# A change to a kernel

A Trainium2 kernel in raw Bass. Each change is traced through the code before it is run; then its result is given, and at the end why.

## The inputs

From the reference program:

~~~python
kernel_name = 'mk_macaron_d1_jaxref_r4_c71fda'
_drawn_inputs = setup_inputs
def setup_inputs(seed: int=0):
    np.random.seed(seed)
    _w = jnp.asarray
    def _L0_attn_setup():
        import jax, jax.numpy as jnp
        import numpy as np
        D_MODEL = 256
        key = jax.random.key(seed)
        kx, kq, kk, kv, ko = jax.random.split(key, 5)
        s = 1.0 / np.sqrt(D_MODEL)
        return {'x': jax.random.normal(kx, (4, 1024, D_MODEL), dtype=jnp.float32), 'W_q': jax.random.normal(kq, (D_MODEL, D_MODEL), dtype=jnp.float32) * s, 'W_k': jax.random.normal(kk, (D_MODEL, D_MODEL), dtype=jnp.float32) * s, 'W_v': jax.random.normal(kv, (D_MODEL, D_MODEL), dtype=jnp.float32) * s, 'W_o': jax.random.normal(ko, (D_MODEL, D_MODEL), dtype=jnp.float32) * s}
    _L0_attn_in = _L0_attn_setup()
    def _L0_ffn_setup():
        import jax, jax.numpy as jnp
        import numpy as np
        B, S, H, FF, E = (4, 1024, 256, 1024, 8)
        EPS = 1e-05
        key = jax.random.key(seed)
        ks = jax.random.split(key, 8)
        std = 0.02
        return {'x': jax.random.normal(ks[0], (B, S, H), jnp.float32), 'norm_weight': jnp.ones((H,), jnp.float32), 'router_w': jax.random.normal(ks[1], (E, H), jnp.float32) * std, 'router_b': jnp.zeros((E,), jnp.float32), 'fc1_w': jax.random.normal(ks[2], (E, FF, H), jnp.float32) * std, 'fc1_b': jnp.zeros((E, FF), jnp.float32), 'fc2_w': jax.random.normal(ks[3], (E, H, FF), jnp.float32) * std, 'fc2_b': jnp.zeros((E, H), jnp.float32)}
    _L0_ffn_in = _L0_ffn_setup()
    _d = {'L0_attn_x': _L0_attn_in['x'], 'L0_attn_W_q': _L0_attn_in['W_q'], 'L0_attn_W_k': _L0_attn_in['W_k'], 'L0_attn_W_v': _L0_attn_in['W_v'], 'L0_attn_W_o': _L0_attn_in['W_o'], 'L0_ffn_norm_weight': _L0_ffn_in['norm_weight'], 'L0_ffn_router_w': _L0_ffn_in['router_w'], 'L0_ffn_router_b': _L0_ffn_in['router_b'], 'L0_ffn_fc1_w': _L0_ffn_in['fc1_w'], 'L0_ffn_fc1_b': _L0_ffn_in['fc1_b'], 'L0_ffn_fc2_w': _L0_ffn_in['fc2_w'], 'L0_ffn_fc2_b': _L0_ffn_in['fc2_b']}
    _x0 = _d['L0_attn_x']
    _d['L0_attn_x'] = jax.random.normal(jax.random.fold_in(jax.random.key(seed), 1), (32, 512, 256), dtype=_x0.dtype)
    del _x0
    return _d
def setup_inputs(seed=0):
    import zlib
    import numpy as np
    out = dict(_drawn_inputs(seed))
    spreads = {'L0_ffn_norm_weight': (1.0, 0.2),
     'L0_ffn_router_b': (0.0, 0.525),
     'L0_ffn_fc1_b': (0.0, 0.276),
     'L0_ffn_fc2_b': (0.0, 0.1)}
    factors = {}
    for name, (base, spread) in spreads.items():
        noise = np.random.default_rng([zlib.crc32(name.encode()), seed]).standard_normal(out[name].shape)
        drawn = base * np.exp(spread * noise) if base else spread * noise
        out[name] = jnp.asarray(drawn.astype(out[name].dtype))
    for name, factor in factors.items():
        out[name] = (out[name] * factor).astype(out[name].dtype)
    return out
~~~

## The kernel

This version passes the check below. Parts that the changes do not touch are left out, as marked.

~~~python
from contextlib import ExitStack
import concourse.bass as bass
from concourse import mybir
from concourse.alu_op_type import AluOpType as ALU
F32 = mybir.dt.float32
F16 = mybir.dt.float16
BF16 = mybir.dt.bfloat16
I32 = mybir.dt.int32
U32 = mybir.dt.uint32
U8 = mybir.dt.uint8
I16 = mybir.dt.int16
ACT = mybir.ActivationFunctionType
AX = mybir.AxisListType
class Steps:
    def __init__(self, engine, sem):
        self.engine, self.sem, self.n = engine, sem, 0
    def done(self, instruction):
        instruction.then_inc(self.sem, 1)
        self.n = self.n + 1
    def sync(self):
        self.engine.wait_ge(self.sem, self.n)
    def link(self, instruction):
        self.done(instruction)
        self.sync()
# ... lines 25 to 31 stand in the diff
    NE, _, FF = fc1_t.shape
    CAP = T // NE
    NT = T // P
    KD = D // P
    KF = FF // P
    TG = S // P
    NG = T // S
    NC = CAP // S
    SLOTS = CAP // P
    FC1 = (2, 3, 7)
    EPS = 1e-5
    WS = 64.0
# ... lines 44 to 46 left out
    BITS = 30
    ROUNDS = ((BITS - 16) // 2, 4, 4)
# ... lines 49 to 53 left out
    RING = 4
    WIDE = 8
# ... lines 56 to 58 left out
    outf = out.rearrange("b s d -> (b s) d")
    x1_d = nc.dram_tensor("x1_d", [T, D], F32).ap()
    z_d = nc.dram_tensor("z_d", [T, D], F32).ap()
    gate_d = nc.dram_tensor("gate_d", [NE * T, 1], F32).ap()
    def group(d, g):
        return d.rearrange("(g j p) d -> g p j d", p=P, j=TG)[g]
# ... lines 65 to 67 left out
    with ctx:
        def sb(name, shape, dt, stack=ctx):
            return stack.enter_context(nc.sbuf_tensor(name, shape, dt))
        def sem(name):
            return ctx.enter_context(nc.semaphore(name))
# ... lines 73 to 75 left out
        ones = sb("ones", [P, P], F32)
        before = sb("before", [P, P], F32)
# ... lines 78 to 92 left out
        rb = sb("rb", [P, NE], F32)
# ... lines 94 to 96 left out
        rws = sb("rws", [P, KD, NE], F32)
# ... lines 98 to 100 left out
        g_l = sb("g_l", [P, KD, D], F16)
        m_h = sb("m_h", [P, KD, D], F16)
        m_l = sb("m_l", [P, KD, D], F16)
        logits = sb("logits", [P, NT, NE], F32)
# ... lines 105 to 111 stand in the diff
        w2_st = sb("w2_st", [P, KF, D], F32, ffn)
        b2_st = sb("b2_st", [P, D], F32, ffn)
        w1_h = sb("w1_h", [P, 2, KD, FF], F16, ffn)
# ... lines 115 to 171 left out
        keys = [sb("key_1", [P, NE * P], F16, rout), sb("key_2", [P, NE * P], F16, rout)]
        byte = sb("byte", [P, 2, NE * P], F16, rout)
        thr_m = sb("thr_m", [P, P], F32, rout)
# ... lines 175 to 198 stand in the diff
        rinv = sb("rinv", [P, TG], F32, att)
        att.close()
        ps = [ctx.enter_context(nc.psum_tensor(f"ps{i}", [P, 2, 512], F32)) for i in range(4)]
        def bank(i):
            return ps[i // 2][:, i % 2, :]
        s_phase = sem("s_phase")
        s_pool, s_dve, s_act = sem("s_pool"), sem("s_dve"), sem("s_act")
        s_const, s_small, s_split = sem("s_const"), sem("s_small"), sem("s_split")
        s_wst = sem("s_wst")
        s_gm, s_gmh = sem("s_gm"), sem("s_gmh")
        s_in = [sem(f"s_in{i}") for i in range(WIDE)]
        s_mv, s_scale, s_z = sem("s_mv"), sem("s_scale"), sem("s_z")
        s_zst = [sem("s_zst0"), sem("s_zst1")]
        s_x2st = [sem("s_x2st0"), sem("s_x2st1")]
        s_tp, s_th, s_tl = sem("s_tp"), sem("s_th"), sem("s_tl")
        s_lg, s_lge = sem("s_lg"), sem("s_lge")
# ... lines 215 to 235 left out
        s_ptp, s_pth, s_ptl = sem("s_ptp"), sem("s_pth"), sem("s_ptl")
        s_o, s_x2 = sem("s_o"), sem("s_x2")
# ... lines 238 to 249 stand in the diff
        ENGINES = 5
        def stage_end(engine, k):
# ... lines 252 to 254 left out
        def _(sp):
            steps = Steps(sp, None)
            for dst, src in ((nw[:, :], norm_w), (rb[:, :], router_b.rearrange("(a e) -> a e", a=1).broadcast_to([P, NE])),
                             (b1[:, :, :], fc1_b),
                             (rw[:, :, :], router_t.rearrange("(k p) e -> p k e", p=P))):
                sp.dma_start(dst, src).then_inc(s_small, 16)
            def attention_weights():
# ... lines 262 to 268 stand in the diff
                    g = WIDE * i + u
                    wait(sp, s_z, g - WIDE + 1)
                    sp.dma_start(xin[:, u], packed(xf, g)).then_inc(s_in[u], 16)
                    if on(g - LEAD):
                        z_out(g - LEAD, (u - LEAD) % 2)
            def z_out(g, v):
                sp.wait_ge(s_z, g + 1)
                sp.dma_start(packed(z_d, g), zz[:, v]).then_inc(s_zst[v], 16)
# ... lines 277 to 282 left out
            sp.dma_start(x1_d.rearrange("(a b) d -> a (b d)", b=8), xf.rearrange("(a b) d -> a (b d)", b=8)).then_inc(s_copy, 16)
            for u in range(2):
                sp.wait_ge(s_zst[u], 16 * (NG // 2))
            stage_end(sp, 1)
            def ffn_loads(layer):
                N0, E0 = layer * NC * NE, layer * NE
                LAST = NC * NE
                def w1_in(E):
                    wait(sp, s_w1, KD * E)
                    sp.dma_start(w1_st[:, :, :], fc1_t[E - E0].rearrange("(k p) f -> p k f", p=P)).then_inc(s_w1d, 16)
                def w2_in(E):
                    wait(sp, s_w2, 4 * E)
                    wait(sp, s_b2, E)
                    sp.dma_start(w2_st[:, :, :], fc2_t[E - E0].rearrange("(k p) d -> p k d", p=P)).then_inc(s_w2d, 16)
                    sp.dma_start(b2_st[:, :], fc2_b[E - E0].rearrange("(a d) -> a d", a=1).broadcast_to([P, D])).then_inc(s_b2d, 16)
                def columns(n):
                    wait(sp, s_h, KF * (n - 1))
                    for t in range(TG):
                        sp.wait_ge(s_xsl, TG * n + t + 1)
                        sp.dma_start_transpose(xt[:, n % 2, :, :, t * P:(t + 1) * P].rearrange("p h k s -> p (h k) s"),
                                               xs[:, t].rearrange("p h d -> p (h d)")).then_inc(s_xt[n % 2], 16)
# ... lines 304 to 306 left out
                sp.wait_ge(s_gate, layer + 1)
                sp.dma_start(gate_d.rearrange("(e t p) a -> t e (p a)", e=NE, p=P), gate[:, :, :]).then_inc(s_gate_d, 16)
# ... lines 309 to 319 left out
                            w2_in(ahead)
            ffn_loads(0)
# ... lines 322 to 344 stand in the diff
                    columns(zc[:, z % 3], zr, s_zc)
            x_in(0)
# ... lines 347 to 349 left out
            for u in range(2):
                sp.wait_ge(s_x2st[u], 16 * (NG // 2))
                sp.wait_ge(s_zst[u], 16 * NG)
# ... lines 353 to 356 left out
        def _(pool):
            steps = Steps(pool, s_pool)
# ... lines 359 to 378 left out
            pool.tensor_copy(one_two_three[:, :], iota_i[:, 1:4]).then_inc(s_const, 1)
            pool.iota(slot_row[:, :], pattern=[[1, SLOTS * P]], base=0, channel_multiplier=0, allow_small_or_imprecise_dtypes=True)
# ... lines 381 to 387 stand in the diff
                steps.link(pool.tensor_tensor(a, v, eps[:, 0:n, :], ALU.add))
                steps.link(pool.tensor_tensor(r, a, minus_half[:, 0:n, :], ALU.pow))
                steps.link(pool.tensor_tensor(q, v, r, ALU.mult))
# ... lines 391 to 403 stand in the diff
            def gate_sums(layer):
                pool.wait_ge(s_mask, layer + 1)
                steps.link(pool.tensor_tensor(gate[:, :, :], mask[:, :, :], p_r[:, :, :], ALU.mult))
# ... lines 407 to 411 left out
                pool.tensor_tensor(gsum[:, 0, :], gsum[:, 0, :], gsum[:, 1, :], ALU.add).then_inc(s_gsum, 1)
            def gates(layer):
                pool.wait_ge(s_ginv, layer + 1)
                pool.tensor_tensor(gate[:, :, :], gate[:, :, :], ginv[:, :].unsqueeze(1).broadcast_to([P, NE, P]), ALU.mult).then_inc(s_gate, 1)
            def ffn_rows(layer, rows, acc):
# ... lines 417 to 436 left out
                def scatter(n):
                    E, c = divmod(n, NC)
                    for t in range(TG):
# ... lines 440 to 443 left out
                        pool.indirect_dma_start(acc, bass.IndirectOffsetOnAxis(ap=tok[:, E % 2, k:k + 1].bitcast(U32), axis=0),
                                                ys[:, n % 2, t, :], None, compute_op=ALU.add).then_inc(s_sc[n % 2], 16)
# ... lines 446 to 460 left out
                pool.sem_inc(s_phase, 1)
            gate_sums(0)
# ... lines 463 to 483 stand in the diff
            gate_sums(1)
            ffn_rows(1, z_d, outf)
            pool.wait_ge(s_phase, ENGINES * 4)
        @block.scalar
        def _(act):
            steps = Steps(act, s_act)
            def copy(dst, src, **kw):
                return act.activation(dst, src, ACT.Copy, **kw)
# ... lines 492 to 496 left out
            copy(nbias[:, 0:1], nws[:, 0:1]).then_inc(s_split, 1)
            def attention_weights():
                act.wait_ge(s_gm, 1)
                for n, dst in enumerate((g_h, m_h)):
                    for k in range(KD):
                        last = copy(dst[:, k, :], bank(4 + n)[:, k * D:(k + 1) * D], scale=WS)
                last.then_inc(s_gmh, 1)
            def th(g, u):
                for k in range(KD):
                    act.wait_ge(s_tp, KD * g + (k + 1))
                    if k == 0:
                        wait(act, s_lg, g - 1)
                    copy(zt_h[:, u, k, :], ps[u][:, k, :]).then_inc(s_th, 1)
# ... lines 510 to 513 left out
            def scan_turns(i):
                for w in range(WIDE // 2):
                    act.wait_ge(s_scale, (WIDE // 2) * i + (w + 1))
                    for v in range(2):
                        g = WIDE * i + (2 * w + v)
                        wait(act, s_tp, KD * (g - 1))
                        wait(act, s_zst[v], 8 * WIDE * i + 16 * w)
                        normalise(zz[:, v], xin[:, 2 * w + v], (2 * w + v) % RING).then_inc(s_z, 1)
# ... lines 522 to 529 left out
            def route(layer):
# ... lines 531 to 535 left out
                for i in range(SEARCH):
                    part = (i >= ROUNDS[0]) + (i >= ROUNDS[0] + ROUNDS[1])
# ... lines 538 to 550 left out
            def ffn(layer):
# ... lines 552 to 558 left out
                def gelu(n, f):
# ... lines 560 to 564 left out
                    act.activation(hf[:, f % HF, :], bank(FC1[f % 3]), ACT.Gelu, bias=b1[:, e, f:f + 1],
                                   scale=1.0 / WS).then_inc(s_gelu, 1)
                    act.wait_ge(s_gelu, KF * n + f + 1)
                    copy(hid_h[:, n % 2, f, :], hf[:, f % HF, :], scale=HS).then_inc(s_hh, 1)
                def w1_hi(E, k):
# ... lines 570 to 572 left out
                    copy(w1_h[:, E % 2, k, :], w1_st[:, k, :], scale=nws[:, k:k + 1]).then_inc(s_w1h, 1)
                def w2_hi(E, h):
# ... lines 575 to 577 left out
                    part = slice(h * KF // 4, (h + 1) * KF // 4)
                    copy(w2_h[:, E % 2, part, :], w2_st[:, part, :], scale=WS).then_inc(s_w2h, 1)
                def y_out(n, t):
# ... lines 581 to 586 left out
                    copy(ys[:, n % 2, t, :], yb[:, t, :], scale=weight[:, E % 2, k:k + 1]).then_inc(s_ys, 1)
# ... lines 588 to 607 left out
                            if c == 2:
                                w2_hi(ahead, t)
# ... lines 610 to 629 stand in the diff
                    if q == 0:
                        wait(act, s_x2, TG * (a - 1))
# ... lines 632 to 645 stand in the diff
                    hi_half(s_u, f, u_h, s_uh, 0)
                if on(a):
                    pth(a, 0)
                    pth(a, 1)
# ... lines 650 to 664 stand in the diff
                    act.wait_ge(s_z, z + (NG + 1))
                    wait(act, s_zc, 16 * TG * z)
                    copy(zr[:, :, 0, :], zz[:, z % 2]).then_inc(s_zrh, 1)
# ... lines 668 to 674 stand in the diff
            route(1)
            ffn(1)
            stage_end(act, 4)
        @block.vector
        def _(dve):
            steps = Steps(dve, s_dve)
# ... lines 681 to 687 left out
            for k in range(KD):
                link(dve.tensor_tensor(rw_l[:, k, :], rws[:, k, :], rw_h[:, k, :], ALU.subtract))
            def attention_weights():
                dve.wait_ge(s_gmh, 1)
# ... lines 692 to 700 stand in the diff
                    last = dve.bn_aggr(mv[:, turn, t, :], bst[:, turn, t, :])
                return last
            def tl(g, u):
                for k in range(KD):
                    dve.wait_ge(s_th, KD * g + (k + 1))
                    dve.tensor_tensor(zt_l[:, u, k, :], ps[u][:, k, :], zt_h[:, u, k, :], ALU.subtract).then_inc(s_tl, 1)
            def group_logits(g, b, earlier=0):
                dve.wait_ge(s_lg, g + (earlier + 1))
                dve.scalar_tensor_tensor(logits[:, bass.ds(g * TG, TG), :], bank(b)[:, 0:TG * NE].rearrange("p (t e) -> p t e", t=TG), 1.0 / WS,
                                         rb[:, :].unsqueeze(1).broadcast_to([P, TG, NE]), ALU.mult, ALU.add).then_inc(s_lge, 1)
            def scan_turns(i):
                for w in range(WIDE // 2):
                    g = WIDE * i + 2 * w
                    wait(dve, s_scale, (WIDE // 2) * i + (w - 1))
                    for v in range(2):
                        dve.wait_ge(s_in[2 * w + v], 16 * i + 16)
                        last = stats(xin[:, 2 * w + v], (2 * w + v) % RING)
                    last.then_inc(s_mv, 1)
                    for v in range(2):
                        if on(g + v - 6):
                            group_logits(g + v - 6, 6 + v)
                        if on(g + v - 4):
# ... lines 723 to 728 stand in the diff
                if g < NG + 4:
                    tl(g - 4, g % 2)
            stage_end(dve, 1)
            def route(layer):
                by_tile = logits[:, :, :]
                mx, inv = rowv[:, 0, :], rowv[:, 1, :]
# ... lines 735 to 740 stand in the diff
                link(dve.tensor_reduce(mx, by_tile, AX.X, ALU.add))
                link(dve.reciprocal(inv, mx))
                dve.tensor_tensor(by_tile, by_tile, over_e(inv), ALU.mult).then_inc(s_route, 1)
# ... lines 744 to 749 left out
                for part in range(3):
                    floor = 0.0 if part == 0 else MARK
                    step = float(1 << (BITS - 2)) if part == 0 else 64.0
# ... lines 753 to 755 left out
                    dve.memset(cut[:, rounds % 2:rounds % 2 + 1], 0.5 - (floor + 3.0 * step) / whole).then_inc(s_cut, 1)
# ... lines 757 to 761 left out
                    for i in range(ROUNDS[part]):
# ... lines 763 to 778 left out
                        if not final:
                            dve.scalar_tensor_tensor(cut[:, rounds % 2:rounds % 2 + 1], cut_unit[:, :], passed[:, :], next_cut[:, :],
                                                     ALU.mult, ALU.add).then_inc(s_cut, 1)
# ... lines 782 to 784 left out
                    if part < 2:
                        at = found_f[:, :]
                        if part == 0:
                            link(dve.tensor_copy(thr[:, :], at))
                            at = thr[:, :].bitcast(F32)
# ... lines 790 to 839 left out
            def count_slots(E, q):
# ... lines 841 to 846 left out
                part = slice(q * (SLOTS // NC), (q + 1) * (SLOTS // NC))
# ... lines 848 to 857 left out
            def ffn(layer):
# ... lines 859 to 872 left out
                def b2_rows(E):
                    dve.wait_ge(s_b2d, 16 * (E + 1))
                    dve.tensor_scalar(b2_now[:, E % 2], b2_st[:, :], YS, None, ALU.mult).then_inc(s_b2, 1)
                def y_bias(n, t):
# ... lines 877 to 880 left out
                    dve.tensor_tensor(yb[:, t, :], bank(4 + t % 2)[:, 0:D], b2_now[:, n // NC % 2], ALU.add).then_inc(s_yb, 1)
                def w2_lo(E, h):
                    dve.wait_ge(s_w2h, 4 * E + h + 1)
                    part = slice(h * KF // 4, (h + 1) * KF // 4)
                    dve.scalar_tensor_tensor(flat(w2_l[:, E % 2, part, :]), flat(w2_st[:, part, :]), WS, flat(w2_h[:, E % 2, part, :]),
                                             ALU.mult, ALU.subtract).then_inc(s_w2, 1)
# ... lines 887 to 920 left out
                            if c == 3:
                                w2_lo(ahead, t)
# ... lines 923 to 933 stand in the diff
                                  pt_h[:, q % 2, 0:P * (q + 1)], ALU.subtract).then_inc(s_ptl, 1)
            def residual(a, q, v, ring):
# ... lines 936 to 949 stand in the diff
                    if q == 0:
                        wait(dve, s_prob, TG * a)
                    link(dve.tensor_reduce(nmax[:, q:q + 1], bank(q)[:, 0:P * (q + 1)], AX.X, ALU.max, negate=True))
# ... lines 953 to 959 stand in the diff
                    wait(dve, s_scale2, r - 1)
                    stats(x2[:, r % 2], 2 + r % 2).then_inc(s_mv2, 1)
# ... lines 962 to 969 stand in the diff
                    ptl(a, 0)
                    ptl(a, 1)
                if on(f):
                    lo_half(s_uh, f, u_l, u_h, s_ul, 1)
                if on(a):
                    residual(a, 0, v, ring)
# ... lines 976 to 988 stand in the diff
            for c in range(NG + DEPTH):
                att_turn(c)
# ... lines 991 to 995 left out
        def _(pe):
            def split3(dst, lhs, rhs, first=True, last=True):
                (lh, ll), (rh, rl) = lhs, rhs
                pe.matmul(dst, lh, rh, start=first, stop=False)
                pe.matmul(dst, lh, rl, start=False, stop=False)
# ... lines 1001 to 1013 stand in the diff
                return z.rearrange("d (p j) -> d j p", j=TG)[:, t]
            def transposes(dst, src, done, free, tokens=in_tiles):
                for k in range(KD):
# ... lines 1017 to 1019 left out
                    last.then_inc(done, 1)
            def logit_products(b, hi, lo):
                for t in range(TG):
                    for k in range(KD):
                        for n, (a, w) in enumerate(((hi, rw_h), (hi, rw_l), (lo, rw_h))):
                            last = pe.matmul(bank(b)[:, t * NE:(t + 1) * NE], a[:, k, t * P:(t + 1) * P], w[:, k, :],
                                             start=(k == 0 and n == 0), stop=(k == KD - 1 and n == 2))
                return last
            pe.wait_ge(s_split, 1)
            def tz(g, v):
                pe.wait_ge(s_z, g + 1)
                transposes(ps[v], zz[:, v], s_tp, lambda k: wait(pe, s_tl, KD * (g - 2) + (k + 1)), in_runs)
            def lg(g, v):
                pe.wait_ge(s_tl, KD * (g + 1))
                wait(pe, s_lge, g - 1)
                logit_products(6 + v, zt_h[:, v], zt_l[:, v]).then_inc(s_lg, 1)
# ... lines 1036 to 1039 left out
                    if on(g - 1):
                        lg(g - 1, (u - 1) % 2)
            for i in range(NG // RING):
# ... lines 1043 to 1048 stand in the diff
                pe.wait_ge(s_route, 3 * layer + 2)
                for b in range(NT // PER):
                    last = pe.transpose(ps[1][:, b // 4, (b % 4) * P:(b % 4 + 1) * P], logits[:, b * PER:(b + 1) * PER, :].rearrange("p t e -> p (t e)"), ident[:, :])
# ... lines 1052 to 1055 left out
                for i in range(SEARCH):
                    pe.wait_ge(s_cnt, SEARCH * layer + i + 1)
                    pe.wait_ge(s_signs, SEARCH * layer + i + 1)
                    pe.matmul(bank(4)[:, 0:3], same_expert[:, :], count[:, :], start=True, stop=True).then_inc(s_tot, 1)
                pe.wait_ge(s_route, 3 * layer + 3)
                pe.transpose(bank(5)[:, 0:P], thr_m[:, :], ident[:, :]).then_inc(s_trp, 1)
# ... lines 1062 to 1064 left out
                pe.matmul(bank(5)[:, P + NE:P + 2 * NE], before[:, :], per_expert[:, EQUAL, :], start=True, stop=True).then_inc(s_trp, 1)
                pe.wait_ge(s_aux, 2 * layer + 2)
                pe.matmul(bank(5)[:, P + 2 * NE:P + 3 * NE], before[:, :], per_expert[:, CHOSEN, :], start=True, stop=True).then_inc(s_trp, 1)
            def ffn(layer):
# ... lines 1069 to 1081 left out
                def fc2(n, t):
# ... lines 1083 to 1088 left out
                    dst = bank(4 + t % 2)[:, 0:D]
                    for f in range(KF):
                        cols = slice(t * P, (t + 1) * P)
# ... lines 1092 to 1118 left out
            def scores(a, v, q):
# ... lines 1120 to 1122 left out
                dst = bank(q)[:, 0:P * (q + 1)]
                for k in range(KD):
                    cols = slice(q * P, (q + 1) * P)
                    split3(dst, (u_h[:, k, cols], u_l[:, k, cols]),
                           (zc[:, v, 0, k, 0:P * (q + 1)], zc[:, v, 1, k, 0:P * (q + 1)]), k == 0, False)
                pe.matmul(bank(q)[:, P * q:P * (q + 1)], ident_b[:, :], causal[:, :], start=False, stop=True).then_inc(s_s, 1)
            def pt(a, q):
# ... lines 1130 to 1136 stand in the diff
            def values(a, q):
# ... lines 1138 to 1146 stand in the diff
                pe.wait_ge(s_zc, 16 * TG * (f + 1))
                wait(pe, s_vl, KD * (f - 1) + (m + 1))
                for k in range(KD):
# ... lines 1150 to 1155 stand in the diff
                    for k in range(KD):
                        cols = slice(t * P, (t + 1) * P)
                        last = split3(ps[2][:, h, (t % 2) * D:(t % 2 + 1) * D], (zc[:, f % 3, 0, k, cols], zc[:, f % 3, 1, k, cols]),
# ... lines 1159 to 1165 stand in the diff
                if on(f):
                    u_part(f, 0)
                if on(a):
# ... lines 1169 to 1179 left out
                    pt(a, 3)
                    values(a, 2)
                if on(f):
# ... lines 1183 to 1193 stand in the diff
            route(1)
            ffn(1)
            stage_end(pe, 4)
def kernel(L0_attn_x, L0_attn_W_q, L0_attn_W_k, L0_attn_W_v, L0_attn_W_o, L0_ffn_norm_weight, L0_ffn_router_w,
# ... lines 1198 to 1201 left out
    def lay(a):
        return np.ascontiguousarray(a)
    experts, ff, _ = L0_ffn_fc1_w.shape
    arrays = {
        "x": lay(L0_attn_x),
# ... lines 1207 to 1212 stand in the diff
        "router_b": lay(L0_ffn_router_b),
        "fc1_t": lay(np.asarray(L0_ffn_fc1_w).transpose(0, 2, 1)),
        "fc1_b": lay(np.asarray(L0_ffn_fc1_b).reshape(experts, ff // 128, 128).transpose(2, 0, 1)),
# ... lines 1216 to 1221 left out
    macaron(nc, out=out, **args)
    r = run_bass_kernel_spmd(nc, [arrays], core_ids=[0])
    return r.results[0]["out"]
~~~

## The check

Each version is built for the chip and then run in the instruction-level simulator with its race detector on. The run must end, and the outputs must be finite and agree with the reference within bounds. A version can fail by a data race, a semaphore race, a deadlock, NaN or inf, wrong values, a read of memory that it has not written, or a refusal by the build. The simulator fills memory that was never written with NaN and refuses most reads of bytes that still belong to an earlier tile.

## Change 1, to the kernel above

~~~diff
--- before.py
+++ after.py
@@ -25,7 +25,7 @@
 def wait(engine, sem, value):
     if value > 0:
         engine.wait_ge(sem, value)
-def macaron(nc, x, wq, wk, wv, wo_t, norm_w, router_t, router_b, fc1_t, fc1_b, fc2_t, fc2_b, out):
+def macaron(nc, x, wq, wk, wv, wo, wo_t, norm_w, router_t, router_b, fc1_t, fc1_b, fc2_t, fc2_b, out):
     P = 128
     B, S, D = x.shape
     T = B * S
@@ -105,7 +105,10 @@
         mv = sb("mv", [P, RING, TG, 2], F32)
         bst = sb("bst", [P, RING, TG, 6], F32)
         nt = sb("nt", [P, 7, RING, TG], F32)
-        zs = sb("zs", [P, RING, TG], F32)
+        zs = sb("zs", [P, WIDE + 2, TG], F32)
+        r16 = sb("r16", [P, KD, 2, NE], F32)
+        r16_h = sb("r16_h", [P, KD, 2, NE], F16)
+        r16_l = sb("r16_l", [P, KD, 2, NE], F16)
         zb = sb("zb", [P, RING, TG], F32)
         ffn = ExitStack()
         w1_st = sb("w1_st", [P, KD, FF], F32, ffn)
@@ -175,24 +178,25 @@
         rout.close()
         ffn.close()
         att = ExitStack()
-        wst = sb("wst", [P, 4, KD, D], F32, att)
+        wst = sb("wst", [P, 5, KD, D], F32, att)
+        wo_r = sb("wo_r", [P, KD, NE], F32, att)
         xin = sb("xin", [P, WIDE, TG, D], F32, att)
+        xa = sb("xa", [P, WIDE, TG, D + NE], F32, att)
+        sigma = sb("sigma", [P, TG], F32, att)
         zz = sb("zz", [P, 2, TG, D], F32, att)
         zt_h = sb("zt_h", [P, 2, KD, S], F16, att)
         zt_l = sb("zt_l", [P, 2, KD, S], F16, att)
         u_h = sb("u_h", [P, KD, S], F16, att)
         u_l = sb("u_l", [P, KD, S], F16, att)
-        v_h = sb("v_h", [P, 2, TG, D], F16, att)
-        v_l = sb("v_l", [P, 2, TG, D], F16, att)
+        v_h = sb("v_h", [P, 2, TG, D + NE], F16, att)
+        v_l = sb("v_l", [P, 2, TG, D + NE], F16, att)
         pr = sb("pr", [P, TG, S], F32, att)
         pt_h = sb("pt_h", [P, 2, S], F16, att)
         pt_l = sb("pt_l", [P, 2, S], F16, att)
-        x2 = sb("x2", [P, 2, TG, D], F32, att)
+        x2 = sb("x2", [P, 2, TG, D + NE], F32, att)
         z2 = sb("z2", [P, 2, TG, D], F32, att)
         zr = sb("zr", [P, TG, 2, D], F16, att)
         zc = sb("zc", [P, 3, 2, KD, S], F16, att)
-        z2r = sb("z2r", [P, TG, 2, D], F16, att)
-        z2c = sb("z2c", [P, 2, 2, KD, S], F16, att)
         nmax = sb("nmax", [P, TG], F32, att)
         nbias = sb("nbias", [P, TG], F32, att)
         rsum = sb("rsum", [P, 2, TG], F32, att)
@@ -238,12 +242,13 @@
         s_u, s_uh, s_ul = sem("s_u"), sem("s_uh"), sem("s_ul")
         s_v, s_vh, s_vl = sem("s_v"), sem("s_vh"), sem("s_vl")
         s_zrh, s_zrl, s_zc = sem("s_zrh"), sem("s_zrl"), sem("s_zc")
-        s_z2h, s_z2l, s_z2c = sem("s_z2h"), sem("s_z2l"), sem("s_z2c")
+        s_rr, s_rrd = sem("s_rr"), sem("s_rrd")
+        s_zrw, s_vrh, s_fin = sem("s_zrw"), sem("s_vrh"), sem("s_fin")
         s_aux, s_trp = sem("s_aux"), sem("s_trp")
         s_mv2, s_scale2, s_z2 = sem("s_mv2"), sem("s_scale2"), sem("s_z2")
         def on(g):
             return 0 <= g < NG
-        DEPTH = 7
+        DEPTH = 6
         def flat(t):
             return t.rearrange("p a b -> p (a b)")
         block = ctx.enter_context(nc.Block())
@@ -262,7 +267,8 @@
                 for dst, src in ((wst[:, 0], wq.rearrange("(k p) e -> p k e", p=P)),
                                  (wst[:, 1], wk.rearrange("(k p) e -> p k e", p=P)),
                                  (wst[:, 2], wv.rearrange("(k p) e -> p k e", p=P)),
-                                 (wst[:, 3], wo_t.rearrange("(k p) e -> p k e", p=P))):
+                                 (wst[:, 3], wo_t.rearrange("(k p) e -> p k e", p=P)),
+                                 (wst[:, 4], wo.rearrange("(k p) e -> p k e", p=P))):
                     sp.dma_start(dst, src).then_inc(s_wst, 16)
             def scan_turns(i):
                 for u in range(WIDE):
@@ -322,23 +328,21 @@
             stage_end(sp, 2)
             def x_in(c):
                 wait(sp, s_x2, TG * (c - WIDE + 1))
-                sp.dma_start(xin[:, c % WIDE], group(x1_d, c)).then_inc(s_in[c % WIDE], 16)
+                sp.dma_start(xa[:, c % WIDE, :, 0:D], group(x1_d, c)).then_inc(s_in[c % WIDE], 16)
             def columns(dst, src, done):
                 for t in range(TG):
                     sp.dma_start_transpose(dst[:, :, :, t * P:(t + 1) * P].rearrange("p h k s -> p (h k) s"),
                                            src[:, t].rearrange("p h d -> p (h d)")).then_inc(done, 16)
             def att_turn(c):
-                z, r, d = c - 1, c - 5, c - 6
+                z, r = c - 1, c - 5
                 if on(c + 2):
                     x_in(c + 2)
                 if on(r):
                     sp.wait_ge(s_x2, TG * (r + 1))
-                    sp.dma_start(group(outf, r), x2[:, r % 2]).then_inc(s_x2st[r % 2], 16)
-                if on(d):
-                    sp.wait_ge(s_z2l, d + 1)
-                    wait(sp, s_lg, NG + d - 1)
-                    columns(z2c[:, d % 2], z2r, s_z2c)
-                    sp.dma_start(group(z_d, d), z2[:, d % 2]).then_inc(s_zst[d % 2], 16)
+                    sp.dma_start(group(outf, r), x2[:, r % 2, :, 0:D]).then_inc(s_x2st[r % 2], 16)
+                if on(r - 1):
+                    sp.wait_ge(s_z2, r)
+                    sp.dma_start(group(z_d, r - 1), z2[:, (r - 1) % 2]).then_inc(s_zst[(r - 1) % 2], 16)
                 if on(z):
                     sp.wait_ge(s_zrl, z + 1)
                     wait(sp, s_s, TG * (z - 2))
@@ -381,7 +385,7 @@
             pool.iota(slot_id[:, :], pattern=[[P, SLOTS]], base=0, channel_multiplier=1, allow_small_or_imprecise_dtypes=True)
             pool.iota(first_row[:, :, 0], pattern=[[T, NE]], base=0, channel_multiplier=0, allow_small_or_imprecise_dtypes=True)
             pool.iota(tile_at[:, :], pattern=[[0, NE]], base=0, channel_multiplier=P, allow_small_or_imprecise_dtypes=True)
-            def row_factors(at, n):
+            def row_factors(at, n, zat):
                 m, v = mv[:, at:at + n, :, 0], mv[:, at:at + n, :, 1]
                 a, r, q, q2, c, r2, minus_m = (nt[:, k, at:at + n, :] for k in range(7))
                 steps.done(pool.tensor_tensor(minus_m, m, minus_one[:, 0:n, :], ALU.mult))
@@ -391,13 +395,13 @@
                 steps.link(pool.tensor_tensor(q2, q, r, ALU.mult))
                 steps.link(pool.tensor_tensor(c, q2, eps[:, 0:n, :], ALU.add))
                 steps.link(pool.tensor_tensor(r2, c, minus_half[:, 0:n, :], ALU.pow))
-                steps.link(pool.tensor_tensor(zs[:, at:at + n, :], r, r2, ALU.mult))
-                return pool.tensor_tensor(zb[:, at:at + n, :], minus_m, zs[:, at:at + n, :], ALU.mult)
+                steps.link(pool.tensor_tensor(zs[:, zat:zat + n, :], r, r2, ALU.mult))
+                return pool.tensor_tensor(zb[:, at:at + n, :], minus_m, zs[:, zat:zat + n, :], ALU.mult)
             def scan_turns(i):
                 for w in range(WIDE // 2):
                     pool.wait_ge(s_mv, (WIDE // 2) * i + (w + 1))
                     wait(pool, s_z, WIDE * i + 2 * (w - 1))
-                    row_factors(2 * w % RING, 2).then_inc(s_scale, 1)
+                    row_factors(2 * w % RING, 2, 2 * w % RING).then_inc(s_scale, 1)
             for i in range(NG // WIDE):
                 scan_turns(i)
             stage_end(pool, 1)
@@ -463,21 +467,20 @@
             ffn_rows(0, z_d, x1_d)
             pool.wait_ge(s_phase, ENGINES * 2)
             def att_turn(c):
-                z, r, d = c - 1, c - 5, c - 6
-                if on(d):
-                    pool.wait_ge(s_z2h, d + 1)
-                    pool.tensor_tensor(z2r[:, :, 1, :], z2[:, d % 2], z2r[:, :, 0, :], ALU.subtract).then_inc(s_z2l, 1)
+                z, r = c - 1, c - 5
                 if on(r):
                     pool.wait_ge(s_mv2, r + 1)
                     wait(pool, s_z2, r - 1)
-                    row_factors(2 + r % 2, 1).then_inc(s_scale2, 1)
+                    wait(pool, s_fin, r - 1)
+                    row_factors(2 + r % 2, 1, WIDE + r % 2).then_inc(s_scale2, 1)
                 if on(z):
                     pool.wait_ge(s_zrh, z + 1)
                     pool.tensor_tensor(zr[:, :, 1, :], zz[:, z % 2], zr[:, :, 0, :], ALU.subtract).then_inc(s_zrl, 1)
                 if on(c):
                     pool.wait_ge(s_mv, c + (NG // 2 + 1))
                     wait(pool, s_z, c + (NG - 1))
-                    row_factors(c % 2, 1).then_inc(s_scale, 1)
+                    wait(pool, s_lge, c + (NG - WIDE + 1))
+                    row_factors(c % 2, 1, c % WIDE).then_inc(s_scale, 1)
             for c in range(NG + DEPTH):
                 att_turn(c)
             stage_end(pool, 3)
@@ -610,20 +613,27 @@
             route(0)
             ffn(0)
             stage_end(act, 2)
-            v_flat_h = v_h.rearrange("p v (h t) d -> p v h (t d)", h=KD)
             def hi_half(ready, n, dst, done, k):
                 act.wait_ge(ready, KD * n + (k + 1))
                 copy(dst[:, k, :], bank(4 + k)).then_inc(done, 1)
+            def v_hi(n, h):
+                act.wait_ge(s_v, KD * n + (h + 1))
+                copy(v_h[:, n % 2, 2 * h:2 * h + 2, 0:D], bank(4 + h).rearrange("p (t d) -> p t d", d=D)).then_inc(s_vh, 1)
+            def v_router_hi(n):
+                act.wait_ge(s_zrw, n + 1)
+                wait(act, s_o, TG * (n - 1))
+                products = bank(7)[:, 0:2 * TG * NE].rearrange("p (t two e) -> p t two e", two=2, e=NE)
+                copy(v_h[:, n % 2, :, D:D + NE], products[:, :, 1, :]).then_inc(s_vrh, 1)
             def pth(a, q):
                 act.wait_ge(s_ptp, TG * a + (q + 1))
                 wait(act, s_o, TG * a + (q - 1))
                 copy(pt_h[:, q % 2, 0:P * (q + 1)], bank(6 + q % 2)[:, 0:P * (q + 1)]).then_inc(s_pth, 1)
-            def rows(dst, src, at, part):
+            def rows(dst, src, at, zat, part):
                 for t in part:
-                    last = act.activation(dst[:, t, :], src[:, t, :], ACT.Identity, bias=zb[:, at, t:t + 1], scale=zs[:, at, t:t + 1])
+                    last = act.activation(dst[:, t, :], src[:, t, 0:D], ACT.Identity, bias=zb[:, at, t:t + 1], scale=zs[:, zat, t:t + 1])
                 return last
             def att_turn(c):
-                z, f, a, r, d = c - 1, c - 3, c - 4, c - 5, c - 6
+                z, f, a, r = c - 1, c - 3, c - 4, c - 5
                 def exponent(q):
                     act.wait_ge(s_max, TG * a + (q + 1))
                     wait(act, s_ptp, TG * (a - 1) + (q + 1))
@@ -632,14 +642,10 @@
                     act.activation(pr[:, q, 0:P * (q + 1)], bank(q)[:, 0:P * (q + 1)], ACT.Exp,
                                    bias=nbias[:, q:q + 1], scale=SCORE, accum_out=rsum[:, a % 2, q:q + 1]).then_inc(s_prob, 1)
                 if on(a):
-                    hi_half(s_v, a, v_flat_h[:, a % 2], s_vh, 1)
+                    v_hi(a, 1)
+                    v_router_hi(a)
                     exponent(0)
                     exponent(1)
-                if on(d):
-                    act.wait_ge(s_z2, d + 1)
-                    wait(act, s_z2c, 16 * TG * d)
-                    copy(z2r[:, :, 0, :], z2[:, d % 2]).then_inc(s_z2h, 1)
-                if on(a):
                     exponent(2)
                     exponent(3)
                 if on(f):
@@ -650,15 +656,15 @@
                 if on(z):
                     act.wait_ge(s_scale, z + (NG // 2 + 1))
                     wait(act, s_zrl, z - 1)
-                    rows(zz[:, z % 2], xin[:, z % WIDE], z % 2, (0, 1))
+                    rows(zz[:, z % 2], xa[:, z % WIDE], z % 2, z % WIDE, (0, 1))
                 if on(f):
                     hi_half(s_u, f, u_h, s_uh, 1)
                 if on(a):
                     pth(a, 2)
                 if on(z):
-                    rows(zz[:, z % 2], xin[:, z % WIDE], z % 2, (2, 3)).then_inc(s_z, 1)
+                    rows(zz[:, z % 2], xa[:, z % WIDE], z % 2, z % WIDE, (2, 3)).then_inc(s_z, 1)
                 if on(f):
-                    hi_half(s_v, f, v_flat_h[:, f % 2], s_vh, 0)
+                    v_hi(f, 0)
                 if on(a):
                     pth(a, 3)
                 if on(z):
@@ -668,7 +674,7 @@
                 if on(r):
                     act.wait_ge(s_scale2, r + 1)
                     wait(act, s_zst[r % 2], 16 * (NG // 2) + 16 * (r // 2))
-                    rows(z2[:, r % 2], x2[:, r % 2], 2 + r % 2, range(TG)).then_inc(s_z2, 1)
+                    rows(z2[:, r % 2], x2[:, r % 2], 2 + r % 2, WIDE + r % 2, range(TG)).then_inc(s_z2, 1)
             for c in range(NG + DEPTH):
                 att_turn(c)
             stage_end(act, 3)
@@ -692,9 +698,21 @@
                 for n, (lo, hi) in enumerate(((g_l, g_h), (m_l, m_h))):
                     for k in range(KD):
                         dve.scalar_tensor_tensor(lo[:, k, :], bank(4 + n)[:, k * D:(k + 1) * D], WS, hi[:, k, :], ALU.mult, ALU.subtract)
+            def router_columns(step):
+                dve.wait_ge(s_rr, step)
+                if step == 1:
+                    for k in range(KD):
+                        last = dve.scalar_tensor_tensor(r16[:, k, 0, :], bank(6)[:, 64:64 + NE], -1.0 / D, rws[:, k, :], ALU.mult, ALU.add)
+                elif step == 2:
+                    last = dve.tensor_copy(wo_r[:, :, :], bank(6)[:, 72:72 + KD * NE].rearrange("p (k e) -> p k e", k=KD))
+                else:
+                    link(dve.tensor_copy(r16[:, :, 1, :], bank(6)[:, 96:96 + KD * NE].rearrange("p (k e) -> p k e", k=KD)))
+                    link(dve.tensor_copy(r16_h[:, :, :, :], r16[:, :, :, :]))
+                    last = dve.tensor_tensor(r16_l[:, :, :, :], r16[:, :, :, :], r16_h[:, :, :, :], ALU.subtract)
+                last.then_inc(s_rrd, 1)
             def stats(src, turn):
                 for t in range(TG):
-                    steps.done(dve.bn_stats(bst[:, turn, t, :], src[:, t, :]))
+                    steps.done(dve.bn_stats(bst[:, turn, t, :], src[:, t, 0:D]))
                 steps.sync()
                 dve.sem_inc(s_passed[1], 1)
                 for t in range(TG):
@@ -723,6 +741,8 @@
                             tl(g + v - 4, v)
             for i in range(NG // WIDE):
                 scan_turns(i)
+                if i < 3:
+                    router_columns(i + 1)
             attention_weights()
             for g in range(NG, NG + 6):
                 group_logits(g - 6, 6 + g % 2)
@@ -735,6 +755,7 @@
                 dve.tensor_copy(counts[:, :, P - 1], tile_at[:, :])
                 over_e = lambda ap: ap.unsqueeze(2).broadcast_to([P, NT, NE])
                 dve.wait_ge(s_lge, NG * (layer + 1))
+                wait(dve, s_fin, NG * layer)
                 link(dve.tensor_reduce(mx, by_tile, AX.X, ALU.max))
                 dve.tensor_tensor(by_tile, by_tile, over_e(mx), ALU.subtract).then_inc(s_route, 1)
                 dve.wait_ge(s_exp, layer + 1)
@@ -923,11 +944,28 @@
             route(0)
             ffn(0)
             stage_end(dve, 2)
-            v_flat_h = v_h.rearrange("p v (h t) d -> p v h (t d)", h=KD)
-            v_flat_l = v_l.rearrange("p v (h t) d -> p v h (t d)", h=KD)
             def lo_half(ready, n, dst, hi, done, k):
                 dve.wait_ge(ready, KD * n + (k + 1))
                 dve.tensor_tensor(dst[:, k, :], bank(4 + k), hi[:, k, :], ALU.subtract).then_inc(done, 1)
+            def v_lo(n, h):
+                dve.wait_ge(s_vh, KD * n + (h + 1))
+                part = slice(2 * h, 2 * h + 2)
+                dve.tensor_tensor(v_l[:, n % 2, part, 0:D], bank(4 + h).rearrange("p (t d) -> p t d", d=D), v_h[:, n % 2, part, 0:D],
+                                  ALU.subtract).then_inc(s_vl, 1)
+            def router_products(n):
+                products = bank(7)[:, 0:2 * TG * NE].rearrange("p (t two e) -> p t two e", two=2, e=NE)
+                dve.wait_ge(s_zrw, n + 1)
+                link(dve.reciprocal(sigma[:, :], zs[:, n % WIDE, :]))
+                dve.scalar_tensor_tensor(xa[:, n % WIDE, :, D:D + NE], products[:, :, 0, :], 1.0 / WS,
+                                         sigma[:, :].unsqueeze(2).broadcast_to([P, TG, NE]), ALU.mult, ALU.mult)
+                dve.wait_ge(s_vrh, n + 1)
+                dve.tensor_tensor(v_l[:, n % 2, :, D:D + NE], products[:, :, 1, :], v_h[:, n % 2, :, D:D + NE], ALU.subtract).then_inc(s_lge, 1)
+            def second_logits(n):
+                dve.wait_ge(s_scale2, n + 1)
+                rows = slice(n * TG, (n + 1) * TG)
+                link(dve.tensor_tensor(logits[:, rows, :], x2[:, n % 2, :, D:D + NE],
+                                       zs[:, WIDE + n % 2, :].unsqueeze(2).broadcast_to([P, TG, NE]), ALU.mult))
+                dve.tensor_tensor(logits[:, rows, :], logits[:, rows, :], rb[:, :].unsqueeze(1).broadcast_to([P, TG, NE]), ALU.add).then_inc(s_fin, 1)
             def ptl(a, q):
                 dve.wait_ge(s_pth, TG * a + (q + 1))
                 dve.tensor_tensor(pt_l[:, q % 2, 0:P * (q + 1)], bank(6 + q % 2)[:, 0:P * (q + 1)],
@@ -936,14 +974,16 @@
                 if q == 0:
                     wait(dve, s_z2, a - 1)
                     wait(dve, s_x2st[v], 16 * (a // 2))
+                    wait(dve, s_fin, a - 1)
+                    dve.wait_ge(s_lge, NG + a + 1)
                     dve.wait_ge(s_prob, TG * (a + 1))
                     link(dve.tensor_scalar(rinv[:, :], rsum[:, v, :], WS, None, ALU.mult))
                     link(dve.reciprocal(rinv[:, :], rinv[:, :]))
                 dve.wait_ge(s_o, TG * a + (q + 1))
-                dve.scalar_tensor_tensor(x2[:, v, q, :], bank(q)[:, 0:D], rinv[:, q:q + 1], xin[:, ring, q, :],
+                dve.scalar_tensor_tensor(x2[:, v, q, :], bank(q)[:, 0:D + NE], rinv[:, q:q + 1], xa[:, ring, q, :],
                                          ALU.mult, ALU.add).then_inc(s_x2, 1)
             def att_turn(c):
-                f, a, r, l = c - 3, c - 4, c - 5, c - 7
+                f, a, r = c - 3, c - 4, c - 5
                 v, ring = a % 2, a % WIDE
                 def biases(q):
                     dve.wait_ge(s_s, TG * a + (q + 1))
@@ -953,7 +993,8 @@
                     dve.tensor_scalar(nbias[:, q:q + 1], nmax[:, q:q + 1], SCORE, None, ALU.mult).then_inc(s_max, 1)
                 if on(a):
                     biases(0)
-                    lo_half(s_vh, a, v_flat_l[:, v], v_flat_h[:, v], s_vl, 1)
+                    router_products(a)
+                    v_lo(a, 1)
                     biases(1)
                 if on(r):
                     dve.wait_ge(s_x2, TG * (r + 1))
@@ -962,8 +1003,8 @@
                 if on(a):
                     biases(2)
                     biases(3)
-                if on(l):
-                    group_logits(l, 7, NG)
+                if on(r - 1):
+                    second_logits(r - 1)
                 if on(f):
                     lo_half(s_uh, f, u_l, u_h, s_ul, 0)
                 if on(a):
@@ -976,13 +1017,13 @@
                     ptl(a, 2)
                     residual(a, 1, v, ring)
                 if on(f):
-                    lo_half(s_vh, f, v_flat_l[:, f % 2], v_flat_h[:, f % 2], s_vl, 0)
+                    v_lo(f, 0)
                 if on(a):
                     ptl(a, 3)
                 if on(c):
                     dve.wait_ge(s_in[c % WIDE], 16 * (NG // WIDE + c // WIDE + 1))
                     wait(dve, s_scale, c + (NG // 2 - 1))
-                    stats(xin[:, c % WIDE], c % 2).then_inc(s_mv, 1)
+                    stats(xa[:, c % WIDE], c % 2).then_inc(s_mv, 1)
                 if on(a):
                     residual(a, 2, v, ring)
                     residual(a, 3, v, ring)
@@ -1001,13 +1042,28 @@
                 return pe.matmul(dst, ll, rh, start=False, stop=last)
             pe.wait_ge(s_const, 1)
             def attention_weights():
-                pe.wait_ge(s_wst, 16 * 4)
+                pe.wait_ge(s_wst, 16 * 5)
                 for a, c, b in ((0, 1, 4), (2, 3, 5)):
                     for m in range(KD):
                         for k in range(KD):
                             last = pe.matmul(bank(b)[:, m * D:(m + 1) * D], wst[:, a, k, m * P:(m + 1) * P], wst[:, c, k, :],
                                              start=(k == 0), stop=(k == KD - 1))
                 last.then_inc(s_gm, 1)
+            def router_columns(step):
+                if step == 1:
+                    for k in range(KD):
+                        last = pe.matmul(bank(6)[:, 64:64 + NE], ones[:, :], rws[:, k, :], start=(k == 0), stop=(k == KD - 1))
+                for m in range(KD):
+                    for k in range(KD):
+                        if step == 2:
+                            pe.wait_ge(s_rrd, 1)
+                            last = pe.matmul(bank(6)[:, 72 + m * NE:72 + (m + 1) * NE], wst[:, 4, k, m * P:(m + 1) * P], r16[:, k, 0, :],
+                                             start=(k == 0), stop=(k == KD - 1))
+                        if step == 3:
+                            pe.wait_ge(s_rrd, 2)
+                            last = pe.matmul(bank(6)[:, 96 + m * NE:96 + (m + 1) * NE], wst[:, 2, k, m * P:(m + 1) * P], wo_r[:, k, :],
+                                             start=(k == 0), stop=(k == KD - 1))
+                last.then_inc(s_rr, 1)
             def in_tiles(z, t):
                 return z[:, t * P:(t + 1) * P]
             def in_runs(z, t):
@@ -1043,6 +1099,8 @@
                 scan_turns(i)
                 if i == 0:
                     attention_weights()
+                if i in (0, 2, 4):
+                    router_columns(i // 2 + 1)
             lg(NG - 1, (NG - 1) % 2)
             stage_end(pe, 1)
             def route(layer):
@@ -1130,7 +1188,7 @@
                 pe.wait_ge(s_prob, TG * a + (q + 1))
                 wait(pe, s_ptl, TG * a + (q - 1))
                 if q == 1:
-                    wait(pe, s_lge, a + (NG - 2))
+                    wait(pe, s_lge, a + (NG + 1))
                 for k in range(q + 1):
                     last = pe.transpose(bank(6 + q % 2)[:, k * P:(k + 1) * P], pr[:, q, k * P:(k + 1) * P], ident[:, :])
                 last.then_inc(s_ptp, 1)
@@ -1138,9 +1196,10 @@
                 pe.wait_ge(s_ptl, TG * a + q + 1)
                 if q == 0:
                     pe.wait_ge(s_vl, KD * (a + 1))
+                    pe.wait_ge(s_lge, NG + a + 1)
                 for k in range(q + 1):
                     cols = slice(k * P, (k + 1) * P)
-                    last = split3(bank(q)[:, 0:D], (pt_h[:, q % 2, cols], pt_l[:, q % 2, cols]), (v_h[:, a % 2, k, :], v_l[:, a % 2, k, :]),
+                    last = split3(bank(q)[:, 0:D + NE], (pt_h[:, q % 2, cols], pt_l[:, q % 2, cols]), (v_h[:, a % 2, k, :], v_l[:, a % 2, k, :]),
                                   k == 0, k == q)
                 last.then_inc(s_o, 1)
             def u_part(f, m):
@@ -1150,6 +1209,14 @@
                     last = split3(ps[2][:, m, :], (g_h[:, k, m * P:(m + 1) * P], g_l[:, k, m * P:(m + 1) * P]),
                                   (zc[:, f % 3, 0, k, :], zc[:, f % 3, 1, k, :]), k == 0, k == KD - 1)
                 last.then_inc(s_u, 1)
+            def router_products(f):
+                for t in range(TG):
+                    for k in range(KD):
+                        for n, (half, w) in enumerate(((0, r16_h), (0, r16_l), (1, r16_h))):
+                            last = pe.matmul(bank(7)[:, 2 * t * NE:2 * (t + 1) * NE], zc[:, f % 3, half, k, t * P:(t + 1) * P],
+                                             w[:, k].rearrange("p two e -> p (two e)"),
+                                             start=(k == 0 and n == 0), stop=(k == KD - 1 and n == 2))
+                last.then_inc(s_zrw, 1)
             def v_part(f, h):
                 pe.wait_ge(s_ul, KD * f + (h + 1))
                 for t in (2 * h, 2 * h + 1):
@@ -1159,7 +1226,7 @@
                                       (m_h[:, k, :], m_l[:, k, :]), k == 0, k == KD - 1)
                 last.then_inc(s_v, 1)
             def att_turn(c):
-                f, a, l = c - 3, c - 4, c - 6
+                f, a = c - 3, c - 4
                 if on(a):
                     for q in range(TG):
                         scores(a, a % 3, q)
@@ -1183,11 +1250,9 @@
                     v_part(f, 1)
                 if on(a):
                     values(a, 3)
-                if on(l):
-                    pe.wait_ge(s_ptl, TG * min(a + 1, NG))
-                    pe.wait_ge(s_z2c, 16 * TG * (l + 1))
-                    pe.wait_ge(s_lge, NG + l)
-                    logit_products(7, z2c[:, l % 2, 0], z2c[:, l % 2, 1]).then_inc(s_lg, 1)
+                if on(f):
+                    wait(pe, s_ptl, TG * (a + 1))
+                    router_products(f)
             for c in range(NG + DEPTH):
                 att_turn(c)
             stage_end(pe, 3)
@@ -1207,6 +1272,7 @@
         "wq": lay(L0_attn_W_q),
         "wk": lay(L0_attn_W_k),
         "wv": lay(L0_attn_W_v),
+        "wo": lay(L0_attn_W_o),
         "wo_t": lay(np.asarray(L0_attn_W_o).T),
         "norm_w": lay(np.asarray(L0_ffn_norm_weight).reshape(-1, 128).T),
         "router_t": lay(np.asarray(L0_ffn_router_w).T),
~~~

### Trace

1. The diff, in order.
- Signature and host: new input `wo`.
- SBUF: `zs` gets 10 slots; new `r16`, `r16_h`, `r16_l`, `wo_r`, `xa`, `sigma`; `wst` gets 5 slices; `v_h`, `v_l`, `x2` widen to D+NE; `z2r`, `z2c` go.
- Semaphores: new `s_rr`, `s_rrd`, `s_zrw`, `s_vrh`, `s_fin`; `DEPTH` 6.
- SP: fifth `wst` load; `x_in` fills `xa`; the `z_d` store waits on `s_z2`.
- Pool: `row_factors` takes `zat`; new waits on `s_fin`, `s_lge`.
- ACT: `v_hi`, `v_router_hi` (reads bank 7); `rows` takes `zat`.
- DVE: `router_columns` (bank 6), `v_lo`, `router_products` (bank 7, `xa`, `sigma`), `second_logits`, wider `residual`.
- PE: `router_columns` into bank 6, `router_products` into bank 7, new waits in `pt`, `values`.

2. Sizes. B=32, S=512, D=256: T=16384, NG=32, TG=4, KD=2, NE=8, WIDE=8, RING=4. `values` writes 264 fp32 columns, inside one 512-column bank.

3. Space of the `att` stack, bytes per partition. `wst` 10240, `wo_r` 64, `xin` 32768, `xa` 33792, `sigma` 16, `zz` 8192, `zt_h`+`zt_l` 8192, `u` 4096, `v` 8448, `pr` 8192, `pt` 4096, `x2` 8448, `z2` 8192, `zr` 4096, `zc` 12288: about 151 KB. The printed persistent tensors add about 10 KB; the rest are left out, so the total cannot be formed. The printed part lies far below the roughly 208 KiB usable.

4. New name `xa`. The `ffn` and `rout` stacks are closed before `att` opens, so `xa` can overlay FFN bytes. Its first write, `x_in(0)`, follows `stage_end(sp, 2)`, whose body is left out. Columns 0:D come from `x_in`; columns D:D+NE from DVE `router_products(a)` before `residual(a)`. `stats` and `rows` read only `0:D`. Every read column has a writer.

5. Bank 6 in the scan phase: existing users. PE `lg(g, v)` writes `bank(6 + v)[:, 0:32]` after `wait(pe, s_lge, g - 1)`, so even groups use bank 6. DVE `group_logits(g, b)` waits `s_lg >= g + 1`, reads the bank and increments `s_lge`. These two waits keep PE and DVE apart on the bank. The Trainium skill, "PSUM — Partial Sum Buffer", states that two engines on one bank and quadrant collide even at disjoint columns, so columns 64, 72 and 96 give no separation from columns 0:32.

6. PE `router_columns(1)`. The PE loop runs `range(NG // RING)` = 8 trips. The head of PE `scan_turns` is left out; the printed tail `lg(g - 1, (u - 1) % 2)` and the final `lg(NG - 1, ...)` fit four groups a trip. After i=0, PE has issued `lg(0)`, `lg(1)`, `lg(2)`, then `attention_weights`, then `router_columns(1)`. Step 1 has no wait: `pe.matmul(bank(6)[:, 64:64 + NE], ones[:, :], rws[:, k, :], ...)`. The highest `s_lge` value PE has waited for is 1, in `lg(2)`. Is the DVE read of group 2 in bank 6 ordered against this write? `group_logits(2, 6)` runs at DVE i=1, w=0 (g=8, g-6=2). DVE i=0 ends with `router_columns(1)`, which waits `s_rr >= 1`. So the PE write precedes `group_logits(2)` through `s_rr`. This pair is ordered.

7. DVE `router_columns(1)` against later PE writes. DVE reads `bank(6)[:, 64:72]` twice, the last instruction incrementing `s_rrd`. The next PE write to bank 6 is `lg(4, 0)`, waiting `s_lge >= 3`. The third increment comes from `group_logits(2)`, issued on DVE after those reads. The PSUM page states that the VectorE queue is strict FIFO; the pair is covered by that later increment. No cycle: PE reaches step 1 needing `tl(2)` and `group_logits(0)`, both in DVE i=0.

8. Steps 2 and 3. PE after i=2 has issued `lg(10)`, which waited `s_lge >= 9` (group 8, bank 6, read). `group_logits(10)` is at DVE i=2, w=0, after DVE `router_columns(2)` waits `s_rr >= 2`. PE needs `tl(10)` (DVE g=14, i=1) and `s_rrd >= 1`: available. `lg(12)` waits `s_lge >= 11`, after the DVE copy. After PE i=4: `lg(18)` waited `s_lge >= 17`; `group_logits(18)` is at DVE i=3, after `router_columns(3)`; `lg(20)` waits 19. `start=True` clears bits only, and the logits of groups 2, 10, 18 are complete, so their data stays. Bank 6 holds on all three steps.

9. `rws` on PE. `pe.wait_ge(s_split, 1)` precedes; `s_split` is incremented by the last ACT setup copy. The writer of `rws` is left out. PE has also passed `s_tl`, incremented on DVE after `link(... rw_l ... rws ...)`, a read of finished `rws`. That chain orders it.

10. Bank 7 in attention, group a. PE turn a+3 ends with `wait(pe, s_ptl, TG * (a + 1))` (previous group), then `router_products`, incrementing `s_zrw` to a+1. Two readers follow in turn a+4:
- ACT `v_router_hi(a)`: `act.wait_ge(s_zrw, n + 1)`, `wait(act, s_o, TG * (n - 1))`, then a copy from `products[:, :, 1, :]`.
- DVE `router_products(a)`: `dve.wait_ge(s_zrw, n + 1)`, the reciprocal, then `scalar_tensor_tensor(xa..., products[:, :, 0, :], ...)`. The wait `dve.wait_ge(s_vrh, n + 1)` stands after this instruction.
Does any other wait order these two bank 7 reads? ACT before its copy: `v_hi(a, 1)` waits `s_v >= 2a+2`, a PE increment from turn a+3. DVE before its read: `biases(0)` waits `s_s >= 4a+1` and `s_prob >= 4a`; the value 4a comes from `exponent(3)` of group a-1, issued before `v_router_hi(a)`. PE `scores(a, 0)` follows `router_products` in PE order; its waits are left out, but `s_vrh` is waited only on DVE in the diff, and `exponent(0)` of group a needs `s_max` from DVE. For a=0: ACT needs `s_v >= 2`, `s_zrw >= 1`; DVE needs `s_s >= 1`, `s_zrw >= 1`. Neither waits on the other. All 128 partitions of bank 7 are read by ScalarE and VectorE with no order, which the PSUM page lists as a collision, reads against reads included.

11. Same-engine neighbours in `router_products`. The `xa` write carries no increment, but the next instruction increments `s_lge`, and `residual` waits `s_lge >= NG + a + 1` before reading `xa`. `sigma` is linked. `zs[n % 8]` was written before `s_scale`, waited on DVE at turn n+2 (`c + NG//2 - 1` = n+17). Its rewrite at c=n+8 waits `s_lge >= n+33`. These close.

12. Remaining counts. `pt(a, 1)` overwrites bank 7 after `s_lge >= a+33`, after both readers. `s_lge` ends at 64, matching `route(1)`; `s_fin` ends at 32, with `second_logits(31)` at c=37, the last of `range(38)`. The `z_d` store for group 31 also falls at c=37. The removed `s_z2l` wait is replaced by `s_z2 >= r`. `x_in(c)` reuses a slot after `s_x2 >= 4(c-7)`. The algebra: `x2·r16` with centred router columns, scaled by `zs`, with WS cancelled by `1/WS` and `rinv`, matches the old logits.

13. Weighing. Bank 6 accesses, counts and values close. The one open fault is step 10: ACT's copy and DVE's first product read bank 7 unordered, from group 0 of the attention phase on, in every group. In time ACT tends to read first, since DVE also awaits the scores, so the result depends on the detector judging order by semaphores and counting two readers on one bank. The forecast is a PSUM bank conflict reported as a data race, with a pass as the alternative.

Verdict before the run: it fails with a data race (chance of passing: 36 in 100).

### Result

The version failed with a data race.

~~~text
PsumBankConflict: PSUM bank conflict (core 0): DVE READ(ps3) and the earlier Activation READ(ps3) both use PSUM bank 7, partitions 0-31, and nothing orders them: the earlier instruction is Activation instruction #1066 and engine DVE is only synchronized with Activation instructions through #1063.
Prior Instruction I-8043 : ACT Activation wait:S[s_zrw]>=1 out=[dt.float16@v_h_set+256:[[2112, 128], [264, 4], [1, 8]]] in=[dt.float32@ps3_set+520:[[1024, 128], [16, 4], [1, 8]], 0, 1, 0] func=ActivationFunctionType.Copy  update:S[s_vrh]++1
Current Instruction I-14164 : DVE TensorScalarPtr wait:S[s_dve]>=449 out=[dt.float32@xa_set+256:[[8448, 128], [264, 4], [1, 8]]] in=[dt.float32@ps3_set+512:[[1024, 128], [16, 4], [1, 8]], 0.015625, dt.float32@sigma_set:[[4, 128], [1, 4], [0, 8]]] op0=AluOpType.mult reverse0=False op1=AluOpType.mult reverse1=False apply_transpose=False is_tensor_scalar_addr=False is_scalar_tensor_tensor=True is_tensor_tensor_scan=False negate_second_output=False 
~~~

## Trying a fix

Step 10 found this fault. Activation #1066, update s_vrh, is the `v_router_hi` copy from ps3 offset 520; DVE's TensorScalarPtr, offset 512, is the `xa` product in `router_products`. DVE knows Activation only through #1063. The s_vrh wait must precede both DVE reads of bank 7.

~~~diff
--- before.py
+++ after.py
@@ -957,7 +957,7 @@
                 dve.wait_ge(s_zrw, n + 1)
                 link(dve.reciprocal(sigma[:, :], zs[:, n % WIDE, :]))
+                dve.wait_ge(s_vrh, n + 1)
                 dve.scalar_tensor_tensor(xa[:, n % WIDE, :, D:D + NE], products[:, :, 0, :], 1.0 / WS,
                                          sigma[:, :].unsqueeze(2).broadcast_to([P, TG, NE]), ALU.mult, ALU.mult)
-                dve.wait_ge(s_vrh, n + 1)
                 dve.tensor_tensor(v_l[:, n % 2, :, D:D + NE], products[:, :, 1, :], v_h[:, n % 2, :, D:D + NE], ALU.subtract).then_inc(s_lge, 1)
             def second_logits(n):
~~~

ACT's copy now completes before either DVE read of bank 7. Its prerequisites, s_v, s_zrw and s_o of group n-2, come from PE work before DVE's group n products, so the earlier wait closes no cycle. Counts and space stay unchanged. PE's next write to bank 7 still follows both readers through s_lge. The remaining risk is a later fault this one hid, or logits close to a routing threshold coming out differently; a pass is likelier. Chance of passing: 83 in 100.

The patched version passed the check.

The pass confirms that, with the `s_vrh` wait moved, no bank conflict or hidden fault shows in the simulator; the patched version was not run on a chip. It cures the fault: the ACT copy is now ordered before the first DVE product. Given up is only the overlap of those two reads; the reciprocal may still overlap the copy. DVE's own `s_zrw` wait is redundant but harmless: `biases(0)` has already waited on `s_s` for later PE work. The printed code shows no other place to mend.

## Why change 1 failed

The rule comes from the Trainium skill, "PSUM — Partial Sum Buffer": two engines on one bank and quadrant at once collide, reads against reads and disjoint columns included. A shared wait on the PE producer leaves its two readers unordered. Before the change, DVE alone read the logit products in this bank, and `ptl` read it behind `dve.wait_ge(s_pth, ...)`. On a chip, an overlap raises `PSUM_COLLISION` and can hand the readers wrong data, per that page.

The trace in hindsight. Step 10 decided it. Step 13's doubt is settled: the checker orders by semaphores and counts two readers on one bank as a conflict. Steps 6 and 8 rested on the left-out head of PE `scan_turns` (four groups a trip); the patched version passed with no bank 6 report, which agrees for the simulator only. Steps 3, 4 and 9, and step 10's remark on the waits of `scores`, also rested on left-out lines. Step 11 is false in one detail: the `s_scale` wait at turn n+2 stands under `if on(c)`, so it does not run for groups 30 and 31; for them the order of `zs` before the reciprocal comes from Pool through `s_zrl`, `s_zc` and `s_zrw`, so its conclusion holds. The trace named no second fault, and the run of the patched version showed none.

To carry over. When a change gives one quadrant of a PSUM bank readers on both ScalarE and VectorE, check that a semaphore orders the two readers against each other; a shared wait on the PE producer orders each only after PE, and disjoint columns do not separate them.
